# A change to a kernel

A Trainium2 kernel in Tile. Each change is traced through the code before it is run; then its result is given, and at the end why.

## The inputs

From the reference program:

~~~python
kernel_name = 'mk_adaln_d1_jaxref_r4_48d38d'
~~~

The reference program's inputs, by name, type and shape:

~~~text
L0_attn_x: float32 [4, 1024, 256]
L0_attn_w_qkv: float32 [768, 256]
L0_attn_b_qkv: float32 [768]
L0_attn_w_o: float32 [256, 256]
L0_attn_b_o: float32 [256]
L0_ffn_gate_weight: float32 [32, 256]
L0_ffn_e_score_correction_bias: float32 [32]
L0_ffn_experts_gate_up: float32 [32, 256, 256]
L0_ffn_experts_down: float32 [32, 256, 128]
L0_ffn_shared_gate_w: float32 [256, 256]
L0_ffn_shared_up_w: float32 [256, 256]
L0_ffn_shared_down_w: float32 [256, 256]
L0_c: float32 [4, 256]
L0_wmod: float32 [256, 1536]
~~~

## The kernel

This version passes the check below. Lines that stand in the diff are not repeated here, as marked.

~~~python
from contextlib import ExitStack
import concourse.bass as bass
import concourse.tile as tile
from concourse import mybir
# ... lines 5 to 10 stand in the diff
P = 128
B, S, D = 4, 1024, 256
H, HD = 16, 16
NG = H // 4
NT = B * S // P
TB = S // P
# ... lines 17 to 22 stand in the diff
TAKEN = 3.0e38
@with_exitstack
def kernel_body(
    ctx: ExitStack,
    tc: tile.TileContext,
    x: bass.AP,
    cT: bass.AP,
    wmod: bass.AP,
    wqT: bass.AP,
    wkT: bass.AP,
    wvT: bass.AP,
    bq: bass.AP,
    bk: bass.AP,
    bv: bass.AP,
    woT: bass.AP,
    bo: bass.AP,
    sel: bass.AP,
    gateT: bass.AP,
    ebias: bass.AP,
    guT: bass.AP,
    dnT: bass.AP,
    sguT: bass.AP,
    sdnT: bass.AP,
    out: bass.AP,
# ... lines 47 to 53 stand in the diff
    def pair(name):
        return ps2.tile([P, 2, 512], F32, tag="pair", name=name)
    def bank(name):
        return ps1.tile([P, 512], F32, tag="bank", name=name)
    x_sb = const.tile([P, NT, D], F32, name="x_sb")
    x_v = x.rearrange("(t p) d -> p t d", p=P)
    out_v = out.rearrange("(t p) d -> p t d", p=P)
    nc.sync.dma_start(out=x_sb[:, 0:TB, :], in_=x_v[:, 0:TB, :])
    ident = const.tile([P, P], F32, name="ident")
    make_identity(nc, ident)
    nhalf = const.tile([P, TB], F32, name="nhalf")
# ... lines 65 to 74 stand in the diff
            for s in list(steps):
                if next(s, s) is s:
                    steps.remove(s)
    lnp = ctx.enter_context(tc.tile_pool(name="lnp", bufs=2))
    attn = ExitStack()
    wp = attn.enter_context(tc.tile_pool(name="wp", bufs=1))
    wq_sb = wp.tile([P, KK, 4 * P], F32, name="wq_sb")
    wk_sb = wp.tile([P, KK, 4 * P], F32, name="wk_sb")
    wv_sb = wp.tile([P, KK, 4 * P], F32, name="wv_sb")
    wo_sb = wp.tile([P, 4, D], F32, name="wo_sb")
    bq_sb = wp.tile([P, NG], F32, name="bq_sb")
    bk_sb = wp.tile([P, NG], F32, name="bk_sb")
# ... lines 87 to 92 stand in the diff
        nc.scalar.dma_start(out=cT_sb, in_=cT)
        nc.scalar.dma_start(out=wmod_sb, in_=wmod)
        for dst, src in (
            (wq_sb, wqT), (wk_sb, wkT), (wv_sb, wvT), (bq_sb, bq), (bk_sb, bk),
            (bv_sb, bv.partition_broadcast(P)),
            (wo_sb, woT), (bo_sb, bo.partition_broadcast(P)), (sel_sb, sel),
        ):
            nc.scalar.dma_start(out=dst, in_=src)
        for b in range(1, B):
            nc.sync.dma_start(
                out=x_sb[:, b * TB : (b + 1) * TB, :], in_=x_v[:, b * TB : (b + 1) * TB, :]
# ... lines 104 to 110 stand in the diff
                    nc.tensor.matmul(
                        pm[:, j * B : (j + 1) * B],
                        wmod_sb[:, kk, part * D + j * P : part * D + (j + 1) * P],
                        sc[:, kk, :],
                        start=(kk == 0),
                        stop=(kk == KK - 1),
                    )
            pv = pm[:, : KK * B].rearrange("p (j b) -> p j b", b=B)
            if one:
# ... lines 120 to 158 stand in the diff
                    xn[:, i, :], x_sb[:, b * TB + t, :],
# ... lines 160 to 172 stand in the diff
    ap2 = attn.enter_context(tc.tile_pool(name="ap2", bufs=2))
    ap4 = attn.enter_context(tc.tile_pool(name="ap4", bufs=4))
    mxs = []
    for i in range(2):
        mx = wp.tile([P, TB, P], F32, name=f"mx_{i}")
        nc.gpsimd.memset(mx, 0.0)
        mxs.append(mx)
# ... lines 180 to 186 stand in the diff
            for kk in range(KK):
                nc.tensor.matmul(
                    pv, hT[b][:, kk, t * P : (t + 1) * P], wv_sb[:, kk, :],
                    start=(kk == 0), stop=(kk == KK - 1),
                )
            nc.vector.tensor_add(v_sb[b][:, t, :], pv, bv_sb)
            yield
    def project(n):
        b, hg = divmod(n, NG)
        qTs[n] = ap2.tile([P, S], F32, name=f"qT_{n}", tag="qT")
        kTs[n] = ap2.tile([P, S], F32, name=f"kT_{n}", tag="kT")
        for w in (wq_sb, wk_sb):
            for half in range(2):
                pq = bank(f"pq_{n}_{half}")
                for kk in range(KK):
                    nc.tensor.matmul(
                        pq, w[:, kk, hg * P : (hg + 1) * P],
                        hT[b][:, kk, half * 512 : (half + 1) * 512],
                        start=(kk == 0), stop=(kk == KK - 1),
                    )
                if w is wq_sb:
                    q_v = qTs[n].rearrange("p (j c a) -> p j c a", j=4, c=4)
                    nc.scalar.activation(
                        q_v[:, :, :, half * 32 : (half + 1) * 32],
                        pq.rearrange("p (a c j) -> p j c a", c=4, j=4),
                        AF.Identity, bias=bq_sb[:, hg : hg + 1],
                    )
                else:
                    nc.scalar.activation(
                        kTs[n][:, half * 512 : (half + 1) * 512], pq,
                        AF.Identity, bias=bk_sb[:, hg : hg + 1],
                    )
    def max_steps(n):
        qT, kT, mx = qTs[n], kTs[n], mxs[n % 2]
        part = ap2.tile([P, 2, TB, 4], F32, name=f"part_{n}", tag="part")
        for i in range(TB):
            for half in range(2):
                for g in (2, 3, 0, 1):
                    rows = slice(32 * g, 32 * g + 32)
                    s1 = bank(f"s1_{n}_{i}_{half}_{g}")
                    nc.tensor.matmul(
                        s1, qT[rows, i * P : (i + 1) * P],
                        kT[rows, half * 512 : (half + 1) * 512],
                        start=True, stop=True,
                    )
                    nc.vector.tensor_reduce(part[:, half, i, g : g + 1], s1, AX.X, ALU.max)
                    yield
        nc.vector.tensor_max(
            mx.rearrange("p i (g r) -> p i g r", r=32)[:, :, :, 0], part[:, 0], part[:, 1]
        )
    def take_off_maxima(n):
        qT, mx = qTs[n], mxs[n % 2]
        for half in range(2):
            pmx = bank(f"pmx_{n}_{half}")
            for i in range(4):
                nc.tensor.transpose(
                    pmx[:, i * P : (i + 1) * P], mx[:, half * 4 + i, :], ident
                )
            cols = slice(half * 512, (half + 1) * 512)
            nc.vector.tensor_sub(qT[:, cols], qT[:, cols], pmx)
    def attend_steps(n):
        qT, kT = qTs[n], kTs[n]
        oTs[n] = ap2.tile([P, 4, 4, 64], F32, name=f"oT_{n}", tag="oT")
        po = pair(f"po_{n}")
        behind = None
        for kc in range(TB):
            pTs = []
            for half in range(2):
                pT = ap4.tile([P, 4, 512], F32, name=f"pT_{n}_{kc}_{half}", tag="pT")
                pTs.append(pT)
                cols = slice(half * 512, (half + 1) * 512)
                for g in range(4):
                    rows = slice(32 * g, 32 * g + 32)
                    s2 = bank(f"s2_{n}_{kc}_{half}_{g}")
                    nc.tensor.matmul(
                        s2, kT[rows, kc * P : (kc + 1) * P], qT[rows, cols],
                        start=True, stop=True,
                    )
                    nc.scalar.activation(pT[:, g, :], s2, AF.Exp, scale=1.0 / HD**0.5)
                    yield
            if behind is not None:
                values(n, *behind, po)
            behind = (kc, pTs)
        values(n, *behind, po)
        ov = ap2.tile([P, 2, 512], F32, name=f"ov_{n}", tag="ov")
        nc.vector.tensor_copy(ov, po)
        pos[n] = ov
    def values(n, kc, pTs, po):
        b, hg = divmod(n, NG)
        for g in range(4):
            v0 = hg * P + 32 * g
            for j in range(4):
                nc.tensor.matmul(
                    po[32 * j : 32 * j + 32, g // 2, (g % 2) * 256 : (g % 2 + 1) * 256],
                    v_sb[b][:, kc, v0 : v0 + 32],
                    pTs[j // 2][:, g, (j % 2) * 256 : (j % 2 + 1) * 256],
                    start=(kc == 0 and g % 2 == 0), stop=(kc == TB - 1),
                    skip_group_check=True,
                )
    def normalize(n, pr):
        ov = pos[n][:, pr, :]
        pd = bank(f"pd_{n}_{pr}")
        nc.tensor.matmul(pd, sel_sb, ov, start=True, stop=True)
        rd = ap2.tile([P, 512], F32, name=f"rd_{n}_{pr}", tag="rd")
        nc.vector.reciprocal(rd, pd)
        nc.vector.tensor_mul(
            oTs[n][:, :, 2 * pr : 2 * pr + 2, :].rearrange("p c g a -> p g c a"),
            ov.rearrange("p (g c a) -> p g c a", g=2, c=4),
            rd.rearrange("p (g c a) -> p g c a", g=2, c=4),
        )
    def project_out(n):
        b, hg = divmod(n, NG)
        pp = bank(f"pp_{n}")
        for i in range(2):
            for c in range(4):
                nc.tensor.matmul(
                    pp[:, i * D : (i + 1) * D],
                    oTs[n][:, c, 2 * i : 2 * i + 2, :].rearrange("p g a -> p (g a)"),
                    wo_sb[:, c, :],
                    start=(c == 0), stop=(c == 3),
                )
        tmp = ap2.tile([P, 2, D], F32, name=f"tmp_{n}", tag="tmp")
        nc.vector.tensor_add(
            tmp, pp.rearrange("p (i d) -> p i d", d=D),
            bo_sb.unsqueeze(1).to_broadcast([P, 2, D]),
        )
        xs = x_sb[:, b * TB + 2 * hg : b * TB + 2 * hg + 2, :]
        for i in range(2):
            nc.gpsimd.tensor_mul(tmp[:, i, :], tmp[:, i, :], ga[:, b, :])
        nc.gpsimd.tensor_add(xs, xs, tmp)
    NU = B * NG
    run(prepare_steps(0))
    project(0)
    for n in range(NU + 1):
        parts = []
        if n > 0:
            parts.append(attend_steps(n - 1))
        if n < NU:
            parts.append(max_steps(n))
        if n % NG == NG - 1 and n + 1 < NU:
            parts.append(prepare_steps(n // NG + 1))
        run(*parts)
        if n > 0:
            normalize(n - 1, 0)
        if n + 1 < NU:
            project(n + 1)
        if n < NU:
            take_off_maxima(n)
        if n > 0:
            normalize(n - 1, 1)
# ... lines 337 to 474 stand in the diff
    def chunks(a):
        return a.reshape(KK, P, -1).transpose(1, 0, 2)
    qkv = f["L0_attn_w_qkv"].reshape(H, 3, HD, D)
    qkv_b = f["L0_attn_b_qkv"].reshape(H, 3, HD)
    w = np.zeros((3, H, 32, D), np.float32)
    w[:, :, 1 : 1 + HD] = qkv.transpose(1, 0, 2, 3)
    bias = np.zeros((3, H, 32), np.float32)
    bias[:, :, 1 : 1 + HD] = qkv_b.transpose(1, 0, 2)
    bias[1:, :, 0] = 1.0
    wo = np.zeros((4, 32, 4, D), np.float32)
    wo[:, 1 : 1 + HD] = f["L0_attn_w_o"].T.reshape(4, 4, HD, D).transpose(1, 2, 0, 3)
    sel = np.zeros((4, 32, 4, 32), np.float32)
    for g in range(4):
        sel[g, 0, g, :] = 1.0
    gu = f["L0_ffn_experts_gate_up"].transpose(0, 2, 1)
    sg, su = f["L0_ffn_shared_gate_w"], f["L0_ffn_shared_up_w"]
    sgu = np.stack([np.concatenate([sg[s], su[s]]).T for s in (slice(0, I), slice(I, 2 * I))])
    return {
        "x": f["L0_attn_x"].reshape(NT * P, D),
        "cT": chunks(f["L0_c"].T),
        "wmod": chunks(f["L0_wmod"]),
        "wqT": chunks(w[0].reshape(4 * P, D).T),
        "wkT": chunks(w[1].reshape(4 * P, D).T),
        "wvT": chunks(w[2].reshape(4 * P, D).T),
        "bq": bias[0].reshape(NG, P).T,
        "bk": bias[1].reshape(NG, P).T,
        "bv": bias[2].reshape(1, 4 * P),
        "woT": wo.reshape(P, 4, D),
        "bo": f["L0_attn_b_o"].reshape(1, D),
# ... lines 504 to 511 stand in the diff
def kernel(**inputs):
    import numpy as np
    import concourse.bacc as bacc
    from concourse.bass_utils import run_bass_kernel_spmd
    nc = bacc.Bacc("TRN2", target_bir_lowering=False, num_devices=1)
    arrays, args = {}, []
    for name, a in _layout(inputs).items():
        a = np.ascontiguousarray(a)
        arrays[f"in_{name}_dram"] = a
        args.append(
            nc.dram_tensor(
                f"in_{name}_dram", a.shape, mybir.dt.from_np(a.dtype), kind="ExternalInput"
            ).ap()
        )
    args.append(nc.dram_tensor("out_dram", (NT * P, D), F32, kind="ExternalOutput").ap())
    with tile.TileContext(nc) as tc:
        kernel_body(tc, *args)
    r = run_bass_kernel_spmd(nc, [arrays], core_ids=[0])
    return r.results[0]["out_dram"].reshape(B, S, D)
~~~

## The check

Each version is built for the chip and then run in the instruction-level simulator with its race detector on. The run must end, and the outputs must be finite and agree with the reference within bounds. A version can fail by a data race, a semaphore race, a deadlock, NaN or inf, wrong values, a read of memory that it has not written, or a refusal by the build. The simulator fills memory that was never written with NaN and refuses most reads of bytes that still belong to an earlier tile. Tile gives a tile its slot at its first write; tiles of one tag take their slots in the order in which the code first writes them, while other ready work may be reordered; a deadlock over slots is found when the kernel is built.

## Change 1, to the kernel above

~~~diff
--- before.py
+++ after.py
@@ -5,6 +5,7 @@
 from concourse.masks import make_identity
 from concourse._compat import with_exitstack
 F32 = mybir.dt.float32
+I32 = mybir.dt.int32
 AF = mybir.ActivationFunctionType
 ALU = mybir.AluOpType
 AX = mybir.AxisListType
@@ -17,6 +18,8 @@
 KK = D // P
 E, I, TOP_K, N_GROUP, TOPK_GROUP = 32, 128, 6, 8, 4
 GS = E // N_GROUP
+NBLK = (S * TOP_K + E * (P - 1)) // P + 1
+NBLK += NBLK % 2
 ROUTE_SCALE = 2.5
 EPS = 1e-5
 LOWEST = -3.0e38
@@ -47,7 +50,6 @@
 ):
     nc = tc.nc
     const = ctx.enter_context(tc.tile_pool(name="const", bufs=1))
-    wexp = ctx.enter_context(tc.tile_pool(name="wexp", bufs=3))
     psum = ExitStack()
     ps1 = psum.enter_context(tc.tile_pool(name="ps1", bufs=6, space=bass.MemoryType.PSUM))
     ps2 = psum.enter_context(tc.tile_pool(name="ps2", bufs=1, space=bass.MemoryType.PSUM))
@@ -65,10 +67,8 @@
     nc.gpsimd.memset(nhalf, -0.5)
     sa = const.tile([P, KK, B], F32, name="sa")
     ca1 = const.tile([P, KK, B], F32, name="ca1")
-    sb = const.tile([P, KK, B], F32, name="sb")
-    cb1 = const.tile([P, KK, B], F32, name="cb1")
-    ga = const.tile([P, B, D], F32, name="ga")
-    gb = const.tile([P, B, D], F32, name="gb")
+    dram = ctx.enter_context(tc.tile_pool(name="dram", bufs=2, space=bass.MemoryType.DRAM))
+    mod_rows = dram.tile([B, 4, D], F32, name="mod_rows", bufs=1)
     def run(*steps):
         steps = list(steps)
         while steps:
@@ -87,6 +87,7 @@
     bv_sb = wp.tile([P, 4 * P], F32, name="bv_sb")
     bo_sb = wp.tile([P, D], F32, name="bo_sb")
     sel_sb = wp.tile([P, P], F32, name="sel_sb")
+    ga = wp.tile([P, B, D], F32, name="ga")
     with tc.tile_pool(name="setup", bufs=1) as sp:
         cT_sb = sp.tile([P, KK, B], F32, name="cT_sb")
         wmod_sb = sp.tile([P, KK, 6 * D], F32, name="wmod_sb")
@@ -104,7 +105,7 @@
             )
         sc = sp.tile([P, KK, B], F32, name="sc")
         nc.scalar.activation(sc, cT_sb, AF.Silu)
-        for dst, part, one in ((sa, 0, 0), (ca1, 1, 1), (sb, 3, 0), (cb1, 4, 1)):
+        for dst, part, one in ((sa, 0, 0), (ca1, 1, 1)):
             pm = bank(f"pm_{part}")
             for j in range(KK):
                 for kk in range(KK):
@@ -120,39 +121,45 @@
                 nc.vector.tensor_scalar(dst, pv, 1.0, None, ALU.add)
             else:
                 nc.vector.tensor_copy(dst, pv)
-        scb = sp.tile([P, KK, B, P], F32, name="scb")
-        nc.vector.tensor_copy(scb, sc.unsqueeze(3).to_broadcast([P, KK, B, P]))
-        for dst, part in ((ga, 2), (gb, 5)):
-            for b in range(B):
-                pg = bank(f"pg_{part}_{b}")
-                for kk in range(KK):
-                    nc.tensor.matmul(
-                        pg[:, :D],
-                        scb[:, kk, b, :],
-                        wmod_sb[:, kk, part * D : (part + 1) * D],
-                        start=(kk == 0),
-                        stop=(kk == KK - 1),
-                    )
-                nc.vector.tensor_copy(dst[:, b, :], pg[:, :D])
-            sgn = sp.tile([P, B, D], F32, name=f"sgn_{part}", tag="sgn")
-            nc.vector.tensor_scalar(sgn, dst, 0.0, 2.0, ALU.is_ge, ALU.mult)
-            neg = sp.tile([P, B, D], F32, name=f"neg_{part}", tag="neg")
-            nc.vector.tensor_scalar(neg, dst, -1.0, 0.25, ALU.mult, ALU.max)
-            nc.vector.tensor_max(dst, dst, neg)
-            nc.vector.scalar_tensor_tensor(dst, sgn, -1.0, dst, ALU.add, ALU.mult)
-    def layernorm_T(b, scale1, shift, dst, base):
-        st = lnp.tile([P, TB, 6], F32, name=f"st_{base}_{b}", tag="st")
-        mv = lnp.tile([P, TB, 2], F32, name=f"mv_{base}_{b}", tag="mv")
+        rows = sp.tile([B, 4, D], F32, name="rows")
+        for half in range(2):
+            pg = bank(f"pg_{half}")
+            for kk in range(KK):
+                nc.tensor.matmul(
+                    pg[:B, :], sc[:, kk, :],
+                    wmod_sb[:, kk, (2 + 2 * half) * D : (4 + 2 * half) * D],
+                    start=(kk == 0), stop=(kk == KK - 1),
+                )
+            nc.vector.tensor_copy(
+                rows[:, 2 * half : 2 * half + 2, :], pg[:B, :].rearrange("p (j d) -> p j d", d=D)
+            )
+        nc.vector.tensor_scalar(rows[:, 2, :], rows[:, 2, :], 1.0, None, ALU.add)
+        for part in (0, 3):
+            row = rows[:, part, :]
+            sgn = sp.tile([B, D], F32, name=f"sgn_{part}", tag="sgn")
+            nc.vector.tensor_scalar(sgn, row, 0.0, 2.0, ALU.is_ge, ALU.mult)
+            neg = sp.tile([B, D], F32, name=f"neg_{part}", tag="neg")
+            nc.vector.tensor_scalar(neg, row, -1.0, 0.25, ALU.mult, ALU.max)
+            nc.vector.tensor_max(row, row, neg)
+            nc.vector.scalar_tensor_tensor(row, sgn, -1.0, row, ALU.add, ALU.mult)
+        nc.sync.dma_start(out=mod_rows[:, :, :], in_=rows)
+        nc.sync.dma_start(out=ga, in_=mod_rows[:, 0, :].partition_broadcast(P))
+    def statistics(b, name):
+        st = lnp.tile([P, TB, 6], F32, name=f"st_{name}_{b}", tag="st")
+        mv = lnp.tile([P, TB, 2], F32, name=f"mv_{name}_{b}", tag="mv")
         for t in range(TB):
             nc.vector.bn_stats(st[:, t, :], x_sb[:, b * TB + t, :])
             nc.vector.bn_aggr(mv[:, t, :], st[:, t, :])
-            yield
-        ve = lnp.tile([P, TB], F32, name=f"ve_{base}_{b}", tag="ve")
-        rstd = lnp.tile([P, TB], F32, name=f"rstd_{base}_{b}", tag="rstd")
+        ve = lnp.tile([P, TB], F32, name=f"ve_{name}_{b}", tag="ve")
+        rstd = lnp.tile([P, TB], F32, name=f"rstd_{name}_{b}", tag="rstd")
         nc.vector.tensor_scalar(ve, mv[:, :, 1], EPS, None, ALU.add)
         nc.gpsimd.tensor_tensor(rstd, ve, nhalf, ALU.pow)
+        return mv, rstd
+    def layernorm_T(b, scale1, shift, dst):
+        mv, rstd = statistics(b, "a")
+        yield
         for half in range(2):
-            xn = lnp.tile([P, 4, D], F32, name=f"xn_{base}_{b}_{half}", tag="xn")
+            xn = ap2.tile([P, 4, D], F32, name=f"xn_{b}_{half}", tag="xn")
             for i in range(4):
                 t = half * 4 + i
                 nc.vector.tensor_scalar(
@@ -160,13 +167,13 @@
                     mv[:, t, 0:1], rstd[:, t : t + 1], ALU.subtract, ALU.mult,
                 )
             for kk in range(KK):
-                pt = bank(f"pt_{base}_{b}_{half}_{kk}")
+                pt = bank(f"pt_{b}_{half}_{kk}")
                 for i in range(4):
                     nc.tensor.transpose(
                         pt[:, i * P : (i + 1) * P], xn[:, i, kk * P : (kk + 1) * P], ident
                     )
                 nc.vector.tensor_scalar(
-                    dst[:, kk, base + half * 512 : base + (half + 1) * 512], pt,
+                    dst[:, kk, half * 512 : (half + 1) * 512], pt,
                     scale1[:, kk, b : b + 1], shift[:, kk, b : b + 1], ALU.mult, ALU.add,
                 )
                 yield
@@ -180,7 +187,7 @@
     hT, v_sb, qTs, kTs, pos, oTs = {}, {}, {}, {}, {}, {}
     def prepare_steps(b):
         hT[b] = ap2.tile([P, KK, S], F32, name=f"hT_{b}", tag="hT")
-        yield from layernorm_T(b, ca1, sa, hT[b], 0)
+        yield from layernorm_T(b, ca1, sa, hT[b])
         v_sb[b] = ap2.tile([P, TB, 4 * P], F32, name=f"v_{b}", tag="v")
         for t in range(TB):
             pv = bank(f"pv_{b}_{t}")
@@ -337,138 +344,336 @@
             project_out(n - 1)
     attn.close()
     psum.close()
-    ps2 = ctx.enter_context(tc.tile_pool(name="ps2f", bufs=3, space=bass.MemoryType.PSUM))
-    ps1 = ctx.enter_context(tc.tile_pool(name="ps1f", bufs=2, space=bass.MemoryType.PSUM))
+    ps1 = ctx.enter_context(tc.tile_pool(name="ps1f", bufs=8, space=bass.MemoryType.PSUM))
     fp = ctx.enter_context(tc.tile_pool(name="fp", bufs=1))
+    f1 = ctx.enter_context(tc.tile_pool(name="f1", bufs=1))
     f2 = ctx.enter_context(tc.tile_pool(name="f2", bufs=2))
     f3 = ctx.enter_context(tc.tile_pool(name="f3", bufs=3))
-    h2T = fp.tile([P, KK, NT * P], F32, name="h2T")
-    acc = fp.tile([P, NT, D], F32, name="acc")
-    comb = fp.tile([P, NT, E], F32, name="comb")
+    f6 = ctx.enter_context(tc.tile_pool(name="f6", bufs=6))
     gate_sb = fp.tile([P, KK, E], F32, name="gate_sb")
     eb_sb = fp.tile([P, E], F32, name="eb_sb")
     nc.sync.dma_start(out=gate_sb, in_=gateT)
     nc.sync.dma_start(out=eb_sb, in_=ebias.partition_broadcast(P))
+    sw1 = fp.tile([P, 2, KK, 2 * I], F32, name="sw1")
+    sw2 = fp.tile([P, 2, D], F32, name="sw2")
+    nc.sync.dma_start(out=sw1, in_=sguT.rearrange("s p k i -> p s k i"))
+    nc.sync.dma_start(out=sw2, in_=sdnT.rearrange("s p d -> p s d"))
+    wgu = fp.tile([P, KK, E * 2 * I], F32, name="wgu")
+    wdn = fp.tile([P, E * D], F32, name="wdn")
+    ones = fp.tile([P, P], F32, name="ones")
+    nc.gpsimd.memset(ones, 1.0)
+    before = fp.tile([P, P], F32, name="before")
+    nc.gpsimd.affine_select(
+        before, ones, pattern=[[1, P]], compare_op=ALU.is_gt, fill=0.0, base=0,
+        channel_multiplier=-1,
+    )
+    upto = fp.tile([P, P], F32, name="upto")
+    nc.gpsimd.affine_select(
+        upto, ones, pattern=[[1, P]], compare_op=ALU.is_ge, fill=0.0, base=0,
+        channel_multiplier=-1,
+    )
+    going = fp.tile([P, E * TB], F32, name="going")
+    nc.gpsimd.memset(going, 1.0)
+    nc.gpsimd.memset(going.rearrange("p (e t) -> p e t", t=TB)[:, :, 0:1], 0.0)
+    steps = fp.tile([E, TB], F32, name="steps")
+    blocks = fp.tile([E, NBLK], F32, name="blocks")
+    nc.gpsimd.iota(
+        steps, pattern=[[P, TB]], base=0, channel_multiplier=0,
+        allow_small_or_imprecise_dtypes=True,
+    )
+    nc.gpsimd.iota(
+        blocks, pattern=[[1, NBLK]], base=0, channel_multiplier=0,
+        allow_small_or_imprecise_dtypes=True,
+    )
+    zero = fp.tile([P, D], F32, name="zero")
+    nc.gpsimd.memset(zero, 0.0)
+    xds = []
+    for i in range(2):
+        xd = dram.tile([NBLK * P, D], F32, name=f"xd_{i}", tag="xd")
+        rows = xd.rearrange("(n p r) d -> n p r d", p=P, r=8)
+        for n in range(NBLK // 8):
+            nc.sync.dma_start(out=rows[n], in_=zero.unsqueeze(1).to_broadcast([P, 8, D]))
+        xds.append(xd)
+    assert D == 2 * I
+    for q in range(4):
+        w = slice(q * E * D // 4, (q + 1) * E * D // 4)
+        for kk in range(KK):
+            nc.sync.dma_start(out=wgu[:, kk, w], in_=guT[:, kk, w])
+        nc.sync.dma_start(out=wdn[:, w], in_=dnT[:, w])
+    regs = [nc.tensor.alloc_register(f"expert_{i}") for i in range(4)]
+    mods, h2s, h2Ts, places, weights, numbers = {}, {}, {}, {}, {}, {}
+    def modulate(b):
+        mods[b] = f2.tile([P, 3, D], F32, name=f"mods_{b}", tag="mods")
+        nc.sync.dma_start(out=mods[b], in_=mod_rows[b, 1:4, :].partition_broadcast(P))
+        mv, rstd = statistics(b, "f")
+        h2 = f1.tile([P, TB, D], F32, name=f"h2_{b}", tag="h2")
+        h2T = f1.tile([P, KK, S], F32, name=f"h2T_{b}", tag="h2T")
+        for t in range(TB):
+            h = h2[:, t, :]
+            nc.vector.scalar_tensor_tensor(
+                h, x_sb[:, b * TB + t, :], mv[:, t, 0:1], mods[b][:, 1, :], ALU.subtract, ALU.mult
+            )
+            nc.vector.scalar_tensor_tensor(
+                h, h, rstd[:, t : t + 1], mods[b][:, 0, :], ALU.mult, ALU.add
+            )
+        for half in range(2):
+            for kk in range(KK):
+                pt = bank(f"pt2_{b}_{half}_{kk}")
+                for i in range(4):
+                    nc.tensor.transpose(
+                        pt[:, i * P : (i + 1) * P],
+                        h2[:, half * 4 + i, kk * P : (kk + 1) * P], ident,
+                    )
+                nc.scalar.copy(h2T[:, kk, half * 512 : (half + 1) * 512], pt)
+        h2s[b], h2Ts[b] = h2, h2T
     def route(b):
+        def temp(slot, *shape):
+            a, c = shape
+            t = f1.tile([P, TB * (E + 8)], F32, name=f"temp_{b}_{slot}", tag=f"temp{slot}")
+            return t[:, : a * c].rearrange("p (a c) -> p a c", c=c)
         pl = bank(f"pl_{b}")
         for t in range(TB):
-            tok = (b * TB + t) * P
             for kk in range(KK):
                 nc.tensor.matmul(
-                    pl[:, t * E : (t + 1) * E], h2T[:, kk, tok : tok + P], gate_sb[:, kk, :],
-                    start=(kk == 0), stop=(kk == KK - 1),
-                )
-        score = f2.tile([P, TB, E], F32, name=f"score_{b}", tag="score")
+                    pl[:, t * E : (t + 1) * E], h2Ts[b][:, kk, t * P : (t + 1) * P],
+                    gate_sb[:, kk, :], start=(kk == 0), stop=(kk == KK - 1),
+                )
+        score = temp(0, TB, E)
         nc.scalar.activation(
             score, pl[:, : TB * E].rearrange("p (t e) -> p t e", e=E), AF.Sigmoid
         )
-        sfc = f2.tile([P, TB, E], F32, name=f"sfc_{b}", tag="sfc")
+        sfc = temp(1, TB, E)
         nc.vector.tensor_add(sfc, score, eb_sb.unsqueeze(1).to_broadcast([P, TB, E]))
-        gsc = f2.tile([P, TB, N_GROUP + 4], F32, name=f"gsc_{b}", tag="gsc")
+        gsc = f1.tile([P, TB, N_GROUP + 4], F32, name=f"gsc_{b}", tag="gsc")
         nc.gpsimd.memset(gsc, LOWEST)
         nc.vector.tensor_reduce(
             gsc[:, :, :N_GROUP], sfc.rearrange("p t (g s) -> p t g s", s=GS), AX.X, ALU.max
         )
-        g8 = f2.tile([P, TB, 8], F32, name=f"g8_{b}", tag="g8")
+        g8 = f1.tile([P, TB, 8], F32, name=f"g8_{b}", tag="g8")
         for t in range(TB):
             nc.vector.max(g8[:, t, :], gsc[:, t, :])
         nc.vector.memset(g8[:, :, TOPK_GROUP:], LOWEST)
-        grep = f2.tile([P, TB, N_GROUP + 4], F32, name=f"grep_{b}", tag="grep")
+        grep = f1.tile([P, TB, N_GROUP + 4], F32, name=f"grep_{b}", tag="grep")
         for t in range(TB):
             nc.vector.match_replace(grep[:, t, :], g8[:, t, :], gsc[:, t, :], TAKEN)
-        gmask = f2.tile([P, TB, N_GROUP], F32, name=f"gmask_{b}", tag="gmask")
+        gmask = f1.tile([P, TB, N_GROUP], F32, name=f"gmask_{b}", tag="gmask")
         nc.vector.tensor_scalar(gmask, grep[:, :, :N_GROUP], TAKEN, None, ALU.is_ge)
-        msc = f2.tile([P, TB, E + 8], F32, name=f"msc_{b}", tag="msc")
+        msc = temp(2, TB, E + 8)
         nc.gpsimd.memset(msc, LOWEST)
-        mm = f2.tile([P, TB, E], F32, name=f"mm_{b}", tag="mm")
+        mm = temp(3, TB, E)
         nc.vector.tensor_mul(
             mm.rearrange("p t (g s) -> p t g s", s=GS),
             sfc.rearrange("p t (g s) -> p t g s", s=GS),
             gmask.unsqueeze(3).to_broadcast([P, TB, N_GROUP, GS]),
         )
         nc.vector.tensor_scalar(msc[:, :, :E], mm, 0.0, None, ALU.add)
-        m8 = f2.tile([P, TB, 8], F32, name=f"m8_{b}", tag="m8")
+        m8 = f1.tile([P, TB, 8], F32, name=f"m8_{b}", tag="m8")
         for t in range(TB):
             nc.vector.max(m8[:, t, :], msc[:, t, :])
         nc.vector.memset(m8[:, :, TOP_K:], LOWEST)
-        mrep = f2.tile([P, TB, E + 8], F32, name=f"mrep_{b}", tag="mrep")
+        mrep = temp(1, TB, E + 8)
         for t in range(TB):
             nc.vector.match_replace(mrep[:, t, :], m8[:, t, :], msc[:, t, :], TAKEN)
-        tw = f2.tile([P, TB, E], F32, name=f"tw_{b}", tag="tw")
-        nc.vector.scalar_tensor_tensor(tw, mrep[:, :, :E], TAKEN, score, ALU.is_ge, ALU.mult)
-        ws = f2.tile([P, TB], F32, name=f"ws_{b}", tag="ws")
-        nc.vector.tensor_reduce(ws, tw, AX.X, ALU.add)
+        chosen = temp(3, E, TB)
+        chosen_t = chosen.rearrange("p e t -> p t e")
+        nc.vector.tensor_scalar(chosen_t, mrep[:, :, :E], TAKEN, None, ALU.is_ge)
+        comb = temp(2, TB, E)
+        nc.vector.tensor_mul(comb, score, chosen_t)
+        ws = f1.tile([P, TB], F32, name=f"ws_{b}", tag="ws")
+        nc.vector.tensor_reduce(ws, comb, AX.X, ALU.add)
         nc.vector.tensor_scalar(ws, ws, 1e-20, None, ALU.add)
         nc.vector.reciprocal(ws, ws)
-        cv = comb[:, b * TB : (b + 1) * TB, :]
-        nc.vector.tensor_mul(cv, tw, ws.unsqueeze(2).to_broadcast([P, TB, E]))
-        nc.vector.tensor_scalar(cv, cv, ROUTE_SCALE, None, ALU.mult)
+        nc.vector.tensor_mul(comb, comb, ws.unsqueeze(2).to_broadcast([P, TB, E]))
+        nc.vector.tensor_scalar(comb, comb, ROUTE_SCALE, None, ALU.mult)
+        flat = chosen.rearrange("p e t -> p (e t)")
+        sums = temp(0, E, TB)
+        sums_f = sums.rearrange("p e t -> p (e t)")
+        nc.vector.tensor_tensor_scan(sums_f, going, flat, 0.0, ALU.mult, ALU.add)
+        earlier = temp(1, 1, E * TB)[:, 0, :]
+        nc.vector.tensor_sub(earlier, sums_f, flat)
+        pr = bank(f"pr_{b}")
+        nc.tensor.matmul(pr[:, : E * TB], ones, earlier, start=True, stop=False)
+        nc.tensor.matmul(pr[:, : E * TB], before, flat, start=False, stop=True)
+        pc = bank(f"pc_{b}")
+        nc.tensor.matmul(pc[:E, 0:1], sums[:, :, TB - 1], ones[:, 0:1], start=True, stop=True)
+        count = f1.tile([E, 1], F32, name=f"count_{b}", tag="count")
+        nc.vector.tensor_copy(count, pc[:E, 0:1])
+        above = f1.tile([E, TB], F32, name=f"above_{b}", tag="above")
+        nc.vector.tensor_scalar(above, steps, count, None, ALU.is_lt)
+        need = f1.tile([E, P], F32, name=f"need_{b}", tag="need")
+        nc.vector.tensor_reduce(need[:, 0:1], above, AX.X, ALU.add)
+        nc.vector.tensor_scalar(need, ones[:E, :], need[:, 0:1], None, ALU.mult)
+        pb = bank(f"pb_{b}")
+        nc.tensor.matmul(pb[:, :E], need, before[:E, :E], start=True, stop=True)
+        nc.tensor.matmul(pb[:E, E : E + 1], upto[:E, :E], need[:, 0:1], start=True, stop=True)
+        base = f1.tile([P, E], F32, name=f"base_{b}", tag="base")
+        nc.vector.tensor_scalar(base, pb[:, :E], float(P), 1.0, ALU.mult, ALU.add)
+        end = f1.tile([E, 1], F32, name=f"end_{b}", tag="end")
+        nc.vector.tensor_copy(end, pb[:E, E : E + 1])
+        past = f1.tile([E, NBLK], F32, name=f"past_{b}", tag="past")
+        nc.vector.tensor_scalar(past, blocks, end, None, ALU.is_ge)
+        pe = bank(f"pe_{b}")
+        nc.tensor.matmul(pe[0:1, :NBLK], ones[:E, 0:1], past, start=True, stop=True)
+        number = f2.tile([1, NBLK], I32, name=f"number_{b}", tag="number")
+        nc.vector.tensor_scalar(
+            number, pe[0:1, :NBLK], float(E - 1), float(2 * I), ALU.min, ALU.mult
+        )
+        numbers[b] = number
+        place = temp(0, E, TB)
+        nc.vector.tensor_add(
+            place, pr[:, : E * TB].rearrange("p (e t) -> p e t", t=TB),
+            base.unsqueeze(2).to_broadcast([P, E, TB]),
+        )
+        nc.vector.tensor_mul(place, place, chosen)
+        p8 = f1.tile([P, TB, 8], F32, name=f"p8_{b}", tag="p8")
+        for t in range(TB):
+            nc.vector.max(p8[:, t, :], place[:, :, t])
+        pi = f2.tile([P, TB, 8], I32, name=f"pi_{b}", tag="pi")
+        nc.vector.tensor_scalar(pi, p8, -1.0, 0.0, ALU.add, ALU.max)
+        wk = f2.tile([P, TB, 8], F32, name=f"wk_{b}", tag="wk")
+        for k in range(TOP_K):
+            is_k = temp(1, TB, E)
+            nc.vector.tensor_tensor(
+                is_k, place.rearrange("p e t -> p t e"),
+                p8[:, :, k : k + 1].to_broadcast([P, TB, E]), ALU.is_equal,
+            )
+            nc.vector.tensor_mul(is_k, is_k, comb)
+            nc.vector.tensor_reduce(wk[:, :, k], is_k, AX.X, ALU.add)
+        places[b], weights[b] = pi, wk
+    def scatter(b):
+        for t in range(TB):
+            for k in range(TOP_K):
+                nc.gpsimd.indirect_dma_start(
+                    out=xds[b % 2][:, :],
+                    out_offset=bass.IndirectOffsetOnAxis(ap=places[b][:, t, k : k + 1], axis=0),
+                    in_=h2s[b][:, t, :], in_offset=None,
+                )
+    def shared_steps(b):
+        for nb in range(4):
+            cols = slice(nb * 256, (nb + 1) * 256)
+            acts = []
+            for s in range(2):
+                gu = bank(f"gu_{b}_{nb}_{s}").rearrange("p (j r) -> p j r", j=2)
+                for j in range(2):
+                    for kk in range(KK):
+                        nc.tensor.matmul(
+                            gu[:, j, :], sw1[:, s, kk, j * I : (j + 1) * I], h2Ts[b][:, kk, cols],
+                            start=(kk == 0), stop=(kk == KK - 1),
+                        )
+                sg = f2.tile([P, 256], F32, name=f"ssg_{b}_{nb}_{s}", tag="sg")
+                nc.scalar.activation(sg, gu[:, 0, :], AF.Silu)
+                a = f2.tile([P, 256], F32, name=f"sa_{b}_{nb}_{s}", tag=f"sact{s}")
+                nc.vector.tensor_mul(a, sg, gu[:, 1, :])
+                acts.append(a)
+                yield
+            pn = bank(f"pn_{b}_{nb}")
+            for j in range(2):
+                for s in range(2):
+                    nc.tensor.matmul(
+                        pn[:, j * D : (j + 1) * D], acts[s][:, j * P : (j + 1) * P],
+                        sw2[:, s, :], start=(s == 0), stop=(s == 1),
+                    )
+            t = b * TB + nb * 2
+            so = f1.tile([P, 2, D], F32, name=f"so_{b}_{nb}", tag="so")
+            nc.vector.tensor_mul(
+                so, pn.rearrange("p (j d) -> p j d", d=D),
+                mods[b][:, 2, :].unsqueeze(1).to_broadcast([P, 2, D]),
+            )
+            nc.vector.tensor_add(x_sb[:, t : t + 2, :], x_sb[:, t : t + 2, :], so)
+            yield
+    def expert_steps(b):
+        xv = xds[b % 2].rearrange("(n j p) d -> n p j d", p=P, j=2)
+        yds[b] = dram.tile([NBLK * P, D], F32, name=f"yd_{b}", tag="yd")
+        yv = yds[b].rearrange("(n j p) d -> n p j d", p=P, j=2)
+        n_pairs = NBLK // 2
+        xT, aT, ex = {}, {}, {}
+        def turn(n):
+            xg = f3.tile([P, 2, D], F32, name=f"xg_{b}_{n}", tag="xg")
+            nc.sync.dma_start(out=xg, in_=xv[n])
+            pt = bank(f"px_{b}_{n}").rearrange("p (k j r) -> p k j r", k=KK, j=2)
+            for j in range(2):
+                for kk in range(KK):
+                    nc.tensor.transpose(pt[:, kk, j, :], xg[:, j, kk * P : (kk + 1) * P], ident)
+            xT[n] = f3.tile([P, KK, 2, P], F32, name=f"xT_{b}_{n}", tag="xT")
+            nc.vector.tensor_copy(xT[n], pt)
+        def up(n):
+            ex[n] = []
+            for j in range(2):
+                reg = regs[2 * (n % 2) + j]
+                nc.tensor.reg_load(reg, numbers[b][0:1, 2 * n + j : 2 * n + j + 1])
+                ex[n].append(nc.tensor.snap(reg, min_val=0, max_val=(E - 1) * 2 * I))
+            pg = bank(f"pg_{b}_{n}").rearrange("p (j i) -> p j i", j=2)
+            for j in range(2):
+                for kk in range(KK):
+                    nc.tensor.matmul(
+                        pg[:, j, :], xT[n][:, kk, j, :],
+                        wgu[:, kk, bass.ds(ex[n][j], 2 * I)],
+                        start=(kk == 0), stop=(kk == KK - 1),
+                    )
+            sg = f2.tile([P, 2, I], F32, name=f"sg_{b}_{n}", tag="sg")
+            nc.scalar.activation(sg, pg[:, :, :I], AF.Silu)
+            a = f2.tile([P, 2, I], F32, name=f"a_{b}_{n}", tag="a")
+            nc.vector.tensor_mul(a, sg, pg[:, :, I:])
+            return a
+        def turn_back(n, a):
+            pt = bank(f"pa_{b}_{n}")
+            for j in range(2):
+                nc.tensor.transpose(pt[:, j * P : (j + 1) * P], a[:, j, :], ident)
+            aT[n] = f2.tile([P, 2, P], F32, name=f"aT_{b}_{n}", tag="aT")
+            nc.vector.tensor_copy(aT[n], pt[:, : 2 * P].rearrange("p (j r) -> p j r", j=2))
+        def down(n):
+            py = bank(f"py_{b}_{n}").rearrange("p (j d) -> p j d", j=2)
+            for j in range(2):
+                nc.tensor.matmul(
+                    py[:, j, :], aT[n][:, j, :], wdn[:, bass.ds(ex[n][j], D)],
+                    start=True, stop=True,
+                )
+            y = f2.tile([P, 2, D], F32, name=f"y_{b}_{n}", tag="y")
+            nc.scalar.copy(y, py)
+            nc.sync.dma_start(out=yv[n], in_=y)
+        turn(0)
+        turn(1)
+        for n in range(n_pairs + 1):
+            a = up(n) if n < n_pairs else None
+            if n + 2 < n_pairs:
+                turn(n + 2)
+            if n > 0:
+                down(n - 1)
+            if n < n_pairs:
+                turn_back(n, a)
+            yield
+    def combine(b):
+        for t in range(TB):
+            acc = f2.tile([P, D], F32, name=f"acc_{b}_{t}", tag="acc")
+            for k in range(TOP_K):
+                yk = f6.tile([P, D], F32, name=f"yk_{b}_{t}_{k}", tag="yk")
+                nc.gpsimd.indirect_dma_start(
+                    out=yk, out_offset=None, in_=yds[b][:, :],
+                    in_offset=bass.IndirectOffsetOnAxis(ap=places[b][:, t, k : k + 1], axis=0),
+                )
+                w = weights[b][:, t, k : k + 1]
+                if k == 0:
+                    nc.vector.tensor_scalar(acc, yk, w, None, ALU.mult)
+                else:
+                    nc.vector.scalar_tensor_tensor(acc, yk, w, acc, ALU.mult, ALU.add)
+            nc.vector.tensor_mul(acc, acc, mods[b][:, 2, :])
+            xs = x_sb[:, b * TB + t, :]
+            nc.vector.tensor_add(xs, xs, acc)
+            nc.sync.dma_start(out=out_v[:, b * TB + t, :], in_=xs)
+    yds = {}
+    for b in range(2):
+        modulate(b)
+        route(b)
+        scatter(b)
+        run(shared_steps(b))
     for b in range(B):
-        run(layernorm_T(b, cb1, sb, h2T, b * S))
-        route(b)
-    NB = NT // 4
-    wts = {}
-    def weights(e):
-        w1 = wexp.tile([P, KK, 2 * I], F32, name=f"w1_{e}", tag="w1")
-        w2 = wexp.tile([P, D], F32, name=f"w2_{e}", tag="w2")
-        nc.sync.dma_start(out=w1, in_=guT[e] if e >= 0 else sguT[e + 2])
-        nc.sync.dma_start(out=w2, in_=dnT[e] if e >= 0 else sdnT[e + 2])
-        wts[e] = (w1, w2)
-    def up(e, nb):
-        w1 = wts[e][0]
-        gu = pair(f"gu_{e}_{nb}")
-        for j in range(2):
-            for kk in range(KK):
-                nc.tensor.matmul(
-                    gu[:, j, :], w1[:, kk, j * I : (j + 1) * I],
-                    h2T[:, kk, nb * 512 : (nb + 1) * 512],
-                    start=(kk == 0), stop=(kk == KK - 1),
-                )
-        sg = f3.tile([P, 512], F32, name=f"sg_{e}_{nb}", tag="sg")
-        nc.scalar.activation(sg, gu[:, 0, :], AF.Silu)
-        a = f3.tile([P, 512], F32, name=f"a_{e}_{nb}", tag="a")
-        nc.vector.tensor_mul(a, sg, gu[:, 1, :])
-        return a
-    def down(e, nb, a):
-        w2 = wts[e][1]
-        b = nb * 4 // TB
-        for half in range(2):
-            pn = bank(f"pn_{e}_{nb}_{half}")
-            for j in range(2):
-                i = half * 2 + j
-                t = nb * 4 + i
-                pj = pn[:, j * D : (j + 1) * D]
-                nc.tensor.matmul(pj, a[:, i * P : (i + 1) * P], w2, start=True, stop=True)
-                if e >= 0:
-                    nc.vector.scalar_tensor_tensor(
-                        acc[:, t, :], pj, comb[:, t, e : e + 1], acc[:, t, :],
-                        ALU.mult, ALU.add,
-                    )
-            t = nb * 4 + half * 2
-            both = acc[:, t : t + 2, :].rearrange("p t d -> p (t d)")
-            if e == -2:
-                nc.scalar.copy(both, pn)
-            elif e == -1:
-                nc.vector.tensor_add(both, both, pn)
-            elif e == E - 1:
-                for j in range(2):
-                    nc.gpsimd.tensor_mul(acc[:, t + j, :], acc[:, t + j, :], gb[:, b, :])
-                nc.gpsimd.tensor_add(
-                    x_sb[:, t : t + 2, :], x_sb[:, t : t + 2, :], acc[:, t : t + 2, :]
-                )
-                nc.sync.dma_start(out=out_v[:, t : t + 2, :], in_=x_sb[:, t : t + 2, :])
-    weights(-2)
-    weights(-1)
-    behind = None
-    for e in range(-2, E):
-        if e + 2 < E:
-            weights(e + 2)
-        for nb in range(NB):
-            a = up(e, nb)
-            if behind is not None:
-                down(*behind)
-            behind = (e, nb, a)
-    down(*behind)
+        run(expert_steps(b))
+        if b + 2 < B:
+            modulate(b + 2)
+            route(b + 2)
+            scatter(b + 2)
+            run(shared_steps(b + 2))
+        combine(b)
 def _layout(i):
     import numpy as np
     f = {k: np.asarray(v) for k, v in i.items()}
@@ -504,8 +709,8 @@
         "sel": sel.reshape(P, P),
         "gateT": chunks(f["L0_ffn_gate_weight"].T),
         "ebias": f["L0_ffn_e_score_correction_bias"].reshape(1, E),
-        "guT": gu.reshape(E, KK, P, 2 * I).transpose(0, 2, 1, 3),
-        "dnT": f["L0_ffn_experts_down"].transpose(0, 2, 1),
+        "guT": gu.reshape(E, KK, P, 2 * I).transpose(2, 1, 0, 3).reshape(P, KK, -1),
+        "dnT": f["L0_ffn_experts_down"].transpose(2, 0, 1).reshape(I, -1),
         "sguT": sgu.reshape(2, KK, P, 2 * I).transpose(0, 2, 1, 3),
         "sdnT": f["L0_ffn_shared_down_w"].T.reshape(2, I, D),
     }
~~~

### Trace

1. Hunks, in order.
- `I32`; `NBLK` = (6144+4064)//128+1 = 79+1 = 80, already even.
- Pool `wexp` goes; `sb`, `cb1`, `gb` go; DRAM pool `dram` with `mod_rows`; `ga` moves to `wp`.
- Setup: two `pg` banks, `rows` [4,4,256], a DRAM round trip into `ga`.
- `statistics` is split out; `xn` moves to `ap2`; `base` leaves `layernorm_T`.
- FFN: PSUM becomes 8 one-bank slots; new pools f1 and f6 beside fp, f2, f3; all expert weights resident; routing to sorted blocks; scatter, experts with register offsets, gather.
- `_layout`: new `guT`, `dnT`.

2. Modulation rows. Half 0 multiplies columns 2D..4D (parts 2, 3), half 1 columns 4D..6D (parts 4, 5). So `rows` holds [ga, shift, scale, gb]. `rows[:, 2, :]` gets +1, and `for part in (0, 3)` applies the old gate function. `modulate` reads `mod_rows[b, 1:4, :]`: index 0 shift, 1 scale, 2 gate, matching its uses. The output `pg[:B, :]` is 512 fp32, one bank. Both readers of `mod_rows` follow the one write, through a pool tile, so Tile orders them.

3. Names: `layernorm_T` uses `ap2`, defined later in the body but before `run(prepare_steps(0))`. `bank` looks up `ps1` at call time, so rebinding it to `ps1f` works. 8 x 2 KiB fills the 16 KiB of PSUM exactly, after `psum.close()`.

4. SBUF in the FFN phase, bytes per partition.
- const: 32768+512+32+32+32 = 33376. lnp: 2x(192+64+32+32) = 640.
- fp: 256+128+4096+2048+65536+32768+1536+1024+32+320+1024 = 108768.
- f1: h2, h2T 16384; four temps 5120; gsc, g8, grep, gmask, m8 1536; ws, count, above, end 128; need 512; base 128; past 320; p8 256; so 2048: 26432.
- f2: 2x(3072+320+256+256+1024+1024+1024+1024+1024+2048+1024) = 24192.
- f3: 3x4096 = 12288. f6: 6144.
- Total 211840. The Trainium skill's SBUF page gives about 208 KiB usable, 212992. It fits by about 1,000. The attention phase is 33376+640+32320+98816+32768 = 197920, which fits.

5. Routing arithmetic. `going` is 0 at t=0 of each expert, so the scan is a running count over t per expert and partition. `earlier` excludes the current one. `ones` sums it over partitions; `before[p,m]` is 1 for m>p, adding lower partitions of the same t. The two matmuls into `pr` are start=True then start=False on the same columns, so they add. `pc` gives counts; `above` counts 128t < count, that is ceil(count/128). `pb[:, :E]` sums blocks of earlier experts. The second matmul into that bank starts on column E; per the skill's PSUM page a start clears bits, not data, so the finished columns survive. `base` = 128*blocks+1, one-based places. `past` compares block with inclusive ends, and the column sum is the number of finished experts: the block's expert, capped at 31, times 256. The largest offset, 7936+256, is 8192, the end of `wgu`; `D == 2 * I` makes it right for `wdn` as well.

6. Places: six nonzero values per token, so `max` returns them in slots 0..5; `pi` = p8-1. `wk` finds its weight by equality, unique per token. The greatest place is below 80*128 by the bound in step 1.

7. Temps with one slot each. temp0: score, sums, place; temp1: sfc, mrep, earlier, is_k; temp2: msc, comb; temp3: mm, chosen. Is an older one read after its successor's first write? `score` is last read by the `comb` multiply, before the scan. `mrep` ends at `chosen`; `earlier` ends at the `pr` matmul, before `is_k`. `sums` ends at `pc`, and `place` depends on `pc` through `base`. `mm` ends at `msc`, and `msc` ends at match_replace. None is.

8. Need in place: output `need` covers its own scalar `need[:, 0:1]`. The column is multiplied by one, so it keeps its value in either order.

9. Never-written DRAM: xd has 10240 rows; `for n in range(NBLK // 8)` writes 10 x 1024 zero rows. For b=2 the padding rows hold batch 0's finite rows, and their results are never gathered. yd gets all 40 pairs before any gather. The 6x8 scatters use distinct rows; all are pool tiles, hence ordered.

10. Expert pipeline. Trip 0: up(0), turn(2), turn_back(0). Trip 20: up(20), turn(22), down(19), turn_back(20). Trip 40: only down(39). xg and xT: at most n, n+1, n+2 live, three slots. Registers: up(20) reloads parity 0; the values that up(18) snapped from it were last used by down(18), in trip 19. up(21) uses the other pair before down(20). Program order is sound; whether the scheduler could move a reload past a matmul rests on register dependencies, which the Trainium skill does not say. Both stand on the one engine.
The products: `xT` [d, tok] as stationary against `wgu` gives [tok, 256]; gate first, up second. `aT` [I, tok] against `wdn` gives [tok, D]. `transpose(2, 1, 0, 3)` and `transpose(2, 0, 1)` match these.

11. Slots of f2 across batches: `mods`, `pi`, `wk` have two slots. After expert_steps(0), the code issues modulate(2), whose `mods_2` takes the slot of `mods_0`; yet combine(0), written later, still reads `mods[0]`, `places[0]` and `weights[0]`. Does this close a cycle? mods_2's load waits for combine(0). Combine(0) needs yd_0, those three tiles, `acc`, `yk` and x_sb rows of batch 0. `acc` and `yk` are used nowhere else, so no first-write order puts it behind batch 2. Its x_sb rows are 0..7, while shared_steps(2) writes rows 16..23. Nothing combine(0) needs comes from batch 2, and ready work may be moved ahead of a blocked load. The wait therefore costs overlap and ends. It would close only if x_sb were tracked as a whole, or if a blocked load stopped the scheduler; the check's text says other ready work may be reordered.

12. Batch 3 repeats this with slot 1. `yd_2` is first written after combine(0) in code order. h2 and h2T have one slot; their readers, scatter and shared_steps, stand before the next modulate.

13. Operand rules: vector ops read at most one PSUM tensor (`pr` with base, `pn` with mods, `pg[:, :, I:]` with sg). gpsimd touches only SBUF and DRAM. All matmul outputs fit a bank: `pr` 256 columns, `px` 512.

14. Residual: shared_steps adds gate times shared to x_sb after `statistics` and `modulate` read the rows; combine adds gate times routed and stores. The sum equals the old one.

15. Weighing: no certain fault was met. The riskiest access is combine(0) reading `mods[0]` after `mods_2` was asked for. It closes because the reads need nothing from batch 2. Next come the register reloads and the margin of about 1,000 bytes. The forecast is a pass, with a slot deadlock as the likeliest alternative.

Verdict before the run: it passes the check (chance of passing: 71 in 100).

### Result

The version passed the check. It also gave the right result on a Trainium2 chip.

## Why change 1 passed

A near version produced NaN or inf:

~~~text
NonfiniteError: xd_2_12548 has 22272 nan elements, 33.984375%
~~~

From that version to this one:

~~~diff
--- before.py
+++ after.py
@@ -542,10 +542,8 @@
         places[b], weights[b] = pi, wk
     def scatter(b):
-        if b >= 2:
-            xds.append(dram.tile([NBLK * P, D], F32, name=f"xd_{b}", tag="xd"))
         for t in range(TB):
             for k in range(TOP_K):
                 nc.gpsimd.indirect_dma_start(
-                    out=xds[b][:, :],
+                    out=xds[b % 2][:, :],
                     out_offset=bass.IndirectOffsetOnAxis(ap=places[b][:, t, k : k + 1], axis=0),
                     in_=h2s[b][:, t, :], in_offset=None,
@@ -585,5 +583,5 @@
             yield
     def expert_steps(b):
-        xv = xds[b].rearrange("(n j p) d -> n p j d", p=P, j=2)
+        xv = xds[b % 2].rearrange("(n j p) d -> n p j d", p=P, j=2)
         yds[b] = dram.tile([NBLK * P, D], F32, name=f"yd_{b}", tag="yd")
         yv = yds[b].rearrange("(n j p) d -> n p j d", p=P, j=2)
~~~

The place most easily broken is the padding. A batch fills 1024 x 6 = 6144 of the 10240 rows of `xd`, yet `xg` loads all of them, two blocks at a time. What keeps those reads defined is the zero fill, `for n in range(NBLK // 8)` with ten writes of 1024 rows for each of two tiles, together with `out=xds[b % 2][:, :]`: batches 2 and 3 keep the same tiles, so a padding row holds a zero or an older batch's finite row.

The near version instead did `xds.append(dram.tile(...))` for `b >= 2`. Nothing fills that tile but the scatter. Its message names `xd_2`: 22272 NaN at 33.984375 % means 65536 elements, which is one `xg` load of 256 rows by 256; 22272 / 256 = 87 whole rows that the scatter did not reach. The rule comes from the check: memory never written is NaN, and the message shows that the new tile `xd_2` counts so.

Padding results are never gathered, but the near version is stopped at the read. What its padding would hold on a chip was not run.

The trace in hindsight. Step 9 decided it: it names the ten zero writes for each tile and the reuse for batch 2. One phrase there is too wide: "For b=2 the padding rows hold batch 0's finite rows"; a row that batch 0 did not use still holds the zero, so both kinds occur, and both are finite.

The recounted totals stand: 211840 and 197920 bytes, a margin of about 1,000, `NBLK` 80, and the register trips of step 10. The result settles the open doubts: the slots of `mods`, `pi` and `wk` close no cycle (step 11), the register reloads did no harm (step 10, which rested on unseen dependency tracking), and the space suffices (step 4).

To carry over. When a kernel gathers tokens into padded blocks and reads whole blocks, check that every padding row is written in the very tile being read; a fresh tile from the same tag does not inherit an earlier tile's fill.
